# A change to a kernel

A Trainium2 kernel in raw Bass. Each change is traced through the code before it is run; then its result is given, and at the end why.

## The inputs

From the reference program:

~~~python
kernel_name = 'mk_decoder_preln_d4_seqx_r8_a0a6e4'
~~~

The reference program's inputs, by name, type and shape:

~~~text
x: float32 [16, 128, 128]
ctx_1024: float32 [16, 128, 128]
fside_SxS2_0: float32 [128, 128]
L0_attn_W_attn: float32 [128, 384]
L0_attn_W_proj: float32 [128, 128]
L0_xattn_ifgate_w: float32 [16, 384]
L0_xattn_ifgate_b: float32 [16]
L0_xattn_outnorm_w: float32 [128]
L0_ffn_w_gate: float32 [128, 8]
L0_ffn_w_noise: float32 [128, 8]
L0_ffn_Wd: float32 [8, 128, 64]
L0_ffn_bd: float32 [8, 64]
L0_ffn_Wu: float32 [8, 64, 128]
L0_ffn_bu: float32 [8, 128]
L1_attn_rotation_params: float32 [16, 8]
L1_attn_entangle_params: float32 [16, 8]
L1_xattn_ln_g: float32 [128]
L1_xattn_ln_b: float32 [128]
L1_xattn_cln_g: float32 [128]
L1_xattn_cln_b: float32 [128]
L1_xattn_Wq: float32 [128, 1024]
L1_xattn_Wkv: float32 [128, 128]
L1_xattn_Wo: float32 [1024, 128]
L1_xattn_Wff1: float32 [128, 1024]
L1_xattn_Wff2: float32 [512, 128]
L1_ffn_W1: float32 [512, 128]
L1_ffn_b1: float32 [512]
L1_ffn_W2: float32 [128, 512]
L1_ffn_b2: float32 [128]
L1_ffn_scale: float32 []
L2_attn_W_in: float32 [128, 512]
L2_attn_conv_w: float32 [256, 1, 4]
L2_attn_conv_b: float32 [256]
L2_attn_W_x: float32 [256, 96]
L2_attn_W_dt: float32 [64, 256]
L2_attn_b_dt: float32 [256]
L2_attn_A_log: float32 [256, 16]
L2_attn_D_param: float32 [256]
L2_attn_W_out: float32 [256, 128]
L2_xattn_W_q: float32 [128, 1024]
L2_xattn_W_k: float32 [128, 1024]
L2_xattn_W_v: float32 [128, 1024]
L2_xattn_W_out: float32 [1024, 128]
L2_xattn_b_out: float32 [128]
L2_ffn_w_gate: float32 [352, 128]
L2_ffn_w_up: float32 [352, 128]
L2_ffn_w_down: float32 [128, 352]
L3_attn_Wq: float32 [128, 512]
L3_attn_bq: float32 [512]
L3_attn_Wk: float32 [128, 512]
L3_attn_bk: float32 [512]
L3_attn_Wv: float32 [128, 512]
L3_attn_bv: float32 [512]
L3_attn_Wo: float32 [512, 128]
L3_attn_bo: float32 [128]
L3_attn_alpha: float32 [8, 64]
L3_attn_aug_param: float32 [1, 8, 64]
L3_attn_ln_scale: float32 [128]
L3_attn_ln_bias: float32 [128]
L3_xattn_w: float32 [1, 1, 128]
L3_xattn_u: float32 [1, 1, 128]
L3_ffn_gate_w: float32 [14, 128]
L3_ffn_w1: float32 [14, 128, 256]
L3_ffn_b1: float32 [14, 256]
L3_ffn_w2: float32 [14, 256, 128]
L3_ffn_b2: float32 [14, 128]
~~~

## The kernel

This version passes the check below. Parts that the changes do not touch are left out, as marked.

~~~python
from contextlib import ExitStack
import numpy as np
import concourse.bass as bass
from concourse import mybir
from concourse.alu_op_type import AluOpType as ALU
F32 = mybir.dt.float32
BF16 = mybir.dt.bfloat16
U32 = mybir.dt.uint32
I32 = mybir.dt.int32
ACT = mybir.ActivationFunctionType
AX = mybir.AxisListType
P = 128
NB = 16
D = 128
QUAD = 4
NQ = NB // QUAD
TOK = NB * P
QT = QUAD * P
# ... lines 19 to 71 left out
        self.nc, self.G, self.tag, self.stack, self.sems = nc, G, tag, ExitStack(), []
# ... lines 73 to 106 left out
def row_stats(nc, s, src, eps, twice=False):
    HALF = NB // 2
# ... lines 109 to 123 left out
        both, apart, spread, apart2 = (small[:, n, bs] for n in range(4))
# ... lines 125 to 151 left out
def variances(nc, dve, own, done, G, bs, eps, twice, link=None):
    st, both, apart, spread = (G.st[:, bs], *(G.spread[:, n, bs] for n in range(3)))
# ... lines 154 to 162 left out
    nc.vector.tensor_scalar(G.rs[:, bs], apart, 1.0 / D, eps, ALU.mult, ALU.add).then_inc(done, 1)
def scales(nc, pool, own, done, G, bs, eps, twice):
    rs, rs2, var, neg_half = G.rs[:, bs], G.rs2[:, bs], G.var[:, bs], G.neg_half[:, bs]
    power = nc.gpsimd.tensor_tensor(rs, rs, neg_half, ALU.pow)
    if not twice:
        power.then_inc(done, 1)
# ... lines 169 to 175 left out
    nc.gpsimd.tensor_tensor(rs, rs, rs2, ALU.mult).then_inc(done, 1)
def normal(ops, G, b):
    return ops.tensor_scalar(G.xn[:, b, :], G.x[:, b, :], G.mean[:, b:b + 1], G.rs[:, b:b + 1], ALU.subtract, ALU.mult)
def keep_clock(nc, G, bank, n):
    for _ in range(n):
        nc.tensor.matmul(G.ps[:, bank, :], G.ident_bf[:], G.mask_kq_bf[:].unsqueeze(1).broadcast_to([P, 4, P]), start=True, stop=True)
class Ahead:
    def __init__(self, nc, G, s, first=NB - QUAD, twice=False, eps=1e-5):
        self.nc, self.G, self.first, self.twice, self.eps = nc, G, first, twice, eps
# ... lines 185 to 187 left out
        G.begun = self
# ... lines 189 to 193 left out
    def scales(self, pool):
        pool.wait_ge(self.ready, 1)
        scales(self.nc, pool, self.own_pool, self.scaled, self.G, slice(0, self.first), self.eps, self.twice)
# ... lines 197 to 210 left out
class Rest:
    def __init__(self, nc, G, s, begun):
        self.nc, self.G, self.first, self.applied, self.twice, self.eps = nc, G, begun.first, begun.applied, begun.twice, begun.eps
# ... lines 214 to 216 left out
    def variances(self, dve):
        variances(self.nc, dve, self.own, self.ready, self.G, self.bs, self.eps, self.twice)
    def scales(self, pool):
        pool.wait_ge(self.ready, 1)
        scales(self.nc, pool, self.own_pool, self.scaled, self.G, self.bs, self.eps, self.twice)
    def share(self, b, me):
        return (b % QUAD == QUAD - 1) == bool(me)
    def early(self, eng, ops, me, q=None):
        for b in range(self.applied, self.first):
            if self.share(b, me) and q in (None, b // QUAD):
                normal(ops, self.G, b).then_inc(self.normed[me], 1)
    def late(self, eng, ops, me, q=None):
        eng.wait_ge(self.scaled, 1)
        for b in range(self.first, NB):
            if self.share(b, me) and q in (None, b // QUAD):
                normal(ops, self.G, b).then_inc(self.normed[me], 1)
    def wait_normed(self, pe, q):
        for me in range(2):
            after(pe, self.normed[me], sum(self.share(b, me) for b in range(self.applied, QUAD * (q + 1))))
class Lead:
    def __init__(self, nc, G, s, weights, banks, gT=None, bT=None):
        self.nc, self.G, self.weights, self.banks, self.gT, self.bT = nc, G, weights, banks, gT, bT
        self.spent, G.spent = G.spent, []
        for handle in G.cleared:
            nc.release_semaphore(handle)
        G.cleared = []
        begun, G.begun = G.begun, None
# ... lines 244 to 251 left out
        nc, G = self.nc, self.G
# ... lines 253 to 258 left out
    def scalar(self, act, q):
        nc, G = self.nc, self.G
        act.wait_ge(self.turned, q + 1)
        dst, bank = G.xnT[:, q * QUAD:(q + 1) * QUAD, :], heads4(G.ps[:, self.banks[q], :])
        if self.gT is None:
            nc.scalar.copy(dst, bank).then_inc(self.stored, 1)
        else:
            nc.scalar.activation(dst, bank, ACT.Identity, bias=self.bT, scale=self.gT).then_inc(self.stored, 1)
# ... lines 267 to 273 stand in the diff
        src, begun, G.begun = (lambda b: G.x[:, b, :]), G.begun, None
    first, G.started = not G.started, True
    spent, G.spent = G.spent, []
    for handle in G.cleared:
        nc.release_semaphore(handle)
    G.cleared = []
    with Scope(nc, G, f"ln_{tag}") as s:
        if begun is None:
            mean, rs, rstd, stats_of, rstd_of = row_stats(nc, s, src, eps, twice)
# ... lines 283 to 287 left out
        def _(sp):
            if first:
                load_rest(nc, G, sp)
            if fetch:
                for group in EARLY:
                    sp.wait_ge(G.loaded[group], 16)
                sp.dma_start(G.pack[fetch], G.aps[fetch]).then_inc(G.loaded[fetch], 16)
            clear_spent(nc, G, sp, spent)
            for group in (weights, *more) if weights else ():
                sp.wait_ge(G.loaded[group], 16)
        @block.vector
        def _(dve):
# ... lines 300 to 318 left out
            if also:
                dve.wait_ge(G.loaded[weights], 16)
                also(dve)
        @block.gpsimd
        def _(pool):
# ... lines 324 to 332 left out
            if also_pool:
                also_pool(pool)
        @block.tensor
        def _(pe):
            if first:
# ... lines 338 to 344 stand in the diff
                    rest.wait_normed(pe, q)
# ... lines 346 to 365 left out
def wide_attention(nc, G, cfg, gT=None, bT=None):
    U, DV, HALF = 2, 64, 4
    STEPS = NB * U
# ... lines 369 to 372 left out
    with Scope(nc, G, cfg.tag) as s:
# ... lines 374 to 386 left out
        (b_made, b_set, x_ready, p_made, q_set, k_set, v_set, scored, bias_added, maxed, exped, inverted, normed, turned,
         copied, summed, o_copied, out_made, added) = (s.sem(n) for n in (
             "b_made", "b_set", "x_ready", "p_made", "q_set", "k_set", "v_set", "scored", "bias_added", "maxed", "exped",
# ... lines 390 to 392 left out
        engine = {name: eng for name, _, _, _, eng in cfg.proj}
# ... lines 394 to 399 left out
        def due(D, late):
            found = [(name, D // U + ahead_of) for name, parity, late_, ahead_of, _ in cfg.proj if (parity, late_) == (D % U, late)]
            return [(name, b) for name, b in found if b < NB] if D < STEPS else []
        def finished(D):
            b = (D - 4) // U
            return b if D >= 4 and D % U == 0 and b < NB else None
        order = [(name, 0) for name in first]
        for D in range(STEPS + 3):
# ... lines 408 to 429 left out
        def _(pe):
# ... lines 431 to 448 left out
            def scores(D):
                b, u = D // U, D % U
                pe.wait_ge(q_set, U * b + u + 1)
                pe.wait_ge(k_set, U * b + u + 1 if own else b + 1)
# ... lines 453 to 469 left out
            def times_v(D):
                b, u = D // U, D % U
                pe.wait_ge(copied, 2 * D + 2)
                pe.wait_ge(v_set, U * b + u + 1 if own else b + 1)
# ... lines 474 to 486 left out
            def finish(b):
                pe.wait_ge(o_copied, U * (b + 1))
# ... lines 489 to 547 left out
        def _(act):
# ... lines 549 to 553 left out
            def exponentials(D, n):
# ... lines 555 to 561 left out
                ins.then_inc(exped, 1)
# ... lines 563 to 591 left out
        def _(dve):
            def maximum(D, n):
# ... lines 594 to 597 left out
                if cfg.bias:
                    values = biased[:, D % 2, n, :]
                    nc.vector.tensor_tensor(values, S_of(D, n), cfg.bias(D % U, n), ALU.add).then_inc(bias_added, 1)
# ... lines 601 to 606 left out
            def invert(D, n):
                dve.wait_ge(exped, 2 * D + n + 1)
                after(dve, normed, 2 * (D - 2) + n + 1)
                nc.vector.reciprocal(recip[:, D % 2, n, :], row_sum[:, D % 2, n, :]).then_inc(inverted, 1)
            def add(b):
                dve.wait_ge(out_made, b + 1)
                if cfg.b_out is not None and b % QUAD == 0:
                    dve.wait_ge(x_ready, b // QUAD + 1)
                nc.vector.tensor_tensor(G.x[:, b, :], G.x[:, b, :], ring("out", b)[:, 0:P], ALU.add).then_inc(added, 1)
                if ahead:
                    dve.wait_ge(added, b + 1)
                    ahead.stats(b)
# ... lines 619 to 679 left out
def narrow_attention(nc, G, tag, w=None, q_scale=None, prepare=None):
    H, DH, U, VP = 16, 8, 2, 32
    SCALE = DH ** -0.5
    STEPS = NB * U
    projected = w is not None
# ... lines 685 to 688 left out
    first, G.started = not G.started, True
    with Scope(nc, G, tag) as s:
# ... lines 691 to 713 left out
        Q, K, V, E = (slice(n * P, (n + 1) * P) for n in range(4))
        block = s.block()
        at = lambda t: (t // U, t % U)
        s_bank = lambda t: 2 * (t % 2)
# ... lines 718 to 728 left out
        def _(pe):
# ... lines 730 to 752 left out
            def turn(t):
                if projected:
                    pe.wait_ge(evened, t + 1)
                else:
                    pe.wait_ge(exped, t + 1)
# ... lines 758 to 783 left out
            def finish(b):
# ... lines 785 to 790 left out
                else:
                    pe.wait_ge(o_copied, U * (b + 1))
# ... lines 793 to 797 left out
            if projected:
                for _ in range(6):
                    nc.tensor.matmul(G.ps[:, O_BANK, 0:P], G.c["ident"], G.c["decay"], start=True, stop=True)
            lead.needs(pe)
            lead.tensor(pe, 0)
            if projected:
                project(0)
                pe.wait_ge(consts, 1)
                keep_clock(nc, G, O_BANK, 4)
            else:
                lead.tensor(pe, 1)
                keep_clock(nc, G, X_BANK, 10)
            for t in range(STEPS + OUT_LAG + 1):
                b, s_ = at(t)
                if t < STEPS:
                    scores(t)
                if not projected and t < OUT_LAG:
                    keep_clock(nc, G, X_BANK, 5)
# ... lines 816 to 819 left out
                if not projected and t < 2:
                    lead.tensor(pe, 2 + t)
# ... lines 822 to 827 stand in the diff
                        lead.wait(pe, NB - 1)
                    times_v(t - V_LAG)
                v = t - OUT_LAG
                if 0 <= v < STEPS and v % U == U - 1:
                    finish(v // U)
        @block.scalar
        def _(act):
            def take(b):
# ... lines 836 to 838 left out
                after(act, scored, U * (b - 1))
# ... lines 840 to 842 left out
                after(act, summed, U * (b - 3))
                heads = G.ps[:, X_BANK, V].rearrange("p (i j d) -> p j i d", i=4, j=4)
                nc.scalar.copy(v_heads[:, b % 4], heads).then_inc(p_taken, 1)
            def take_o(t):
                b, s_ = at(t)
                if projected:
                    if s_ == U - 1:
# ... lines 850 to 862 left out
            for t in range(STEPS + V_LAG + 1):
                b, s_ = at(t)
                if t < STEPS:
# ... lines 866 to 873 left out
                    ins.then_inc(exped, 1)
# ... lines 875 to 880 left out
                if V_LAG <= t < STEPS + V_LAG:
                    take_o(t - V_LAG)
        @block.vector
        def _(dve):
            def sums(t):
                dve.wait_ge(exped, t + 1)
# ... lines 887 to 900 left out
            def add(b):
                dve.wait_ge(out_made, b + 1)
                nc.vector.tensor_tensor(G.x[:, b, :], G.x[:, b, :], G.ps[:, X_BANK, E], ALU.add).then_inc(added, 1)
# ... lines 904 to 912 left out
            if prepare:
                lead.needs(dve)
                prepare(dve)
# ... lines 916 to 932 left out
            for t in range(STEPS + OUT_LAG + 1):
                b, s_ = at(t)
                if t < STEPS:
                    dve.wait_ge(scored, t + 1)
                    after(dve, exped, t - 1)
                    nc.vector.tensor_reduce(neg_max[:, t % 2, :], by_head(S_of(t), 8), AX.X, ALU.max, negate=True).then_inc(maxed, 1)
                if projected and 1 <= t < STEPS + 1:
                    sums(t - 1)
                if projected and t < 2:
                    lead.rest.late(dve, nc.vector, 0, t + 1 + t)
# ... lines 943 to 949 stand in the diff
                    dve.wait_ge(turned, v + 1)
                    after(dve, summed, v - 1)
                    if projected:
                        nc.vector.tensor_tensor(probsT[:, v % 2, :, :], by_head(T_all, 8),
                                                G.c["decay"].unsqueeze(1).broadcast_to([P, 8, P]), ALU.mult).then_inc(copied, 1)
                    else:
                        nc.vector.tensor_copy(probsT[:, v % 2, :, :], by_head(T_all, 8)).then_inc(copied, 1)
                v = t - OUT_LAG
# ... lines 958 to 963 stand in the diff
            def keys(b):
# ... lines 965 to 967 left out
                else:
                    lead.wait(pool, b)
                    source = G.xnT[:, b, :]
                after(pool, scored, U * (b - 1))
# ... lines 972 to 975 left out
                if not projected:
                    after(pool, summed, U * (b - 3))
# ... lines 978 to 985 left out
            for t in range(STEPS + OUT_LAG + 1):
                b, s_ = at(t)
                if projected and 0 < t <= STEPS:
# ... lines 989 to 996 left out
                if t == (STEPS if projected else DONE):
# ... lines 998 to 1004 left out
def l1_attn(nc, G):
    w = G.w["l1_attn"]
    with Scope(nc, G, "l1_attn_in") as s:
        q_scale = s.sb("q_scale", [P, 1])
        own = s.sem("own")
        def prepare(dve):
            nc.vector.scalar_tensor_tensor(q_scale[:], w["rot"], 8 ** -0.5, w["ent"], ALU.mult, ALU.mult).then_inc(own, 1)
            dve.wait_ge(own, 1)
        narrow_attention(nc, G, "l1_attn", q_scale=q_scale[:], prepare=prepare)
class Wkv:
    SCANS, PIECES = 4, 8
    def __init__(self, nc, G, s):
        self.nc, self.G, self.w = nc, G, G.w["l3_rwkv"]
# ... lines 1018 to 1031 left out
    def scalar(self, act, t):
        nc, G = self.nc, self.G
        if t == 0:
            act.wait_ge(G.loaded["ctxT"], 16)
# ... lines 1036 to 1039 left out
        quad = slice(t // 4 * QUAD, (t // 4 + 1) * QUAD)
        if t % 4 == 1:
            nc.scalar.activation(self.ek[:, quad, 1:1 + P], G.ctxT[:, quad, :], ACT.Exp).then_inc(self.ek_set, 1)
        else:
            nc.scalar.activation(self.cur[:, quad, :], G.ctxT[:, quad, :], ACT.Exp, bias=self.w["u"]).then_inc(self.cur_set, 1)
    def decay(self, pool):
        nc, keep = self.nc, self.keep
        for rows in (self.ek, self.ekv):
            nc.gpsimd.memset(rows[:, :, 0:1], 0.0)
            nc.gpsimd.memset(rows[:, :, 1 + P:2 + P], 0.0)
        link = Link(pool, self.zeroed)
        link(nc.gpsimd.memset(keep[:], 0.0))
        link(nc.gpsimd.memset(keep[:, :, 1:1 + P], 1.0))
        pool.wait_ge(self.ew_set, 1)
        flat = keep[:].rearrange("p b t -> p (b t)")
        nc.gpsimd.tensor_scalar(flat, flat, self.ew[:, 0:1], None, ALU.mult)
    def gpsimd(self, pool, t, wait_keys):
        nc, G = self.nc, self.G
        if t == 0:
            self.decay(pool)
        if t % 2 == 0 and 2 <= t <= 4 * NQ:
# ... lines 1061 to 1066 left out
            else:
                pool.wait_ge(self.cur_set, q + 1)
                nc.gpsimd.tensor_tensor(self.cur_v[:, quad, :], self.cur[:, quad, :], G.ctxT[:, quad, :], ALU.mult).then_inc(self.own_set, 1)
# ... lines 1070 to 1101 left out
        quad = slice(q * QUAD, (q + 1) * QUAD)
# ... lines 1103 to 1105 left out
        quad = slice(q * QUAD, (q + 1) * QUAD)
# ... lines 1107 to 1117 left out
def l1_xattn(nc, G):
# ... lines 1119 to 1127 left out
    LAST = NQ - 1
# ... lines 1129 to 1165 left out
            def add(q):
                dve.wait_ge(out_made, q + 1)
                x = G.x[:, q * QUAD:(q + 1) * QUAD, :]
                nc.vector.tensor_tensor(x, x, heads4(G.ps[:, OUT[q % 2], :]), ALU.add).then_inc(added, 1)
                dve.wait_ge(added, q + 1)
# ... lines 1171 to 1207 left out
        self.nc, self.G, self.w = nc, G, G.w["l2_mamba"]
# ... lines 1209 to 1220 left out
        nc, G = self.nc, self.G
# ... lines 1222 to 1224 left out
        nc, G, TAPS = self.nc, self.G, self.TAPS
# ... lines 1226 to 1231 left out
        nc, G = self.nc, self.G
# ... lines 1233 to 1236 left out
        nc, G, w, NS = self.nc, self.G, self.w, self.NS
# ... lines 1238 to 1253 left out
        nc, G = self.nc, self.G
# ... lines 1255 to 1266 left out
def l1_ffn(nc, G, kept):
# ... lines 1268 to 1270 left out
    with Scope(nc, G, "l1_ffn") as s:
# ... lines 1272 to 1315 left out
        def _(pe):
            def prepare(q):
# ... lines 1318 to 1407 left out
            def add(q):
                dve.wait_ge(out_made, q + 1)
                dve.wait_ge(biased, q + 1)
                x = G.x[:, q * QUAD:(q + 1) * QUAD, :]
                nc.vector.tensor_tensor(x, x, heads4(G.ps[:, OUT[q % 2], :]), ALU.add).then_inc(added, 1)
# ... lines 1413 to 1459 left out
def l2_xattn(nc, G):
    w = G.w["l2_xattn"]
    with Scope(nc, G, "l2_xattn_in") as s:
        bias = s.sb("bias", [P, 16, P])
        own = s.sem("own")
        def prepare(dve, u):
# ... lines 1466 to 1474 left out
def top_two(nc, dve, own, G, logits, top8, work, gates, n, nb=NB, link=None):
# ... lines 1476 to 1480 left out
    same, rank, more, keep = (work[:, j, :, :] for j in range(4))
# ... lines 1482 to 1496 left out
def l0_mlstm_and_moe(nc, G):
    wm = G.w["l0_moe"]
    E, CH = 8, 4
    w = G.w["l0_mlstm"]
    H, DH, CAP, EPS = 8, 16, 15.0, 5e-5
# ... lines 1502 to 1504 left out
    with Scope(nc, G, "l0_mlstm") as s:
# ... lines 1506 to 1520 left out
        decay = s.sb("decay", [P, 2, H, P])
# ... lines 1522 to 1527 left out
        (prepared, gates_made, gates_set, logs_set, own, own_pool, rows_set, floor_set, cols_turned,
         cols_set, spread, high_set, high_taken, split_set, q_ready, e_made, s_made, exped, multiplied, summed, o_copied,
         o_turned, o_read, squared, ms_set, rrms_set, evened, added, half_set) = (s.sem(n) for n in (
             "prepared", "gates_made", "gates_set", "logs_set", "own", "own_pool", "rows_set",
             "floor_set", "cols_turned", "cols_set", "spread", "high_set", "high_taken", "split_set", "q_ready",
             "e_made", "s_made", "exped", "multiplied", "summed", "o_copied", "o_turned", "o_read", "squared", "ms_set", "rrms_set",
# ... lines 1534 to 1548 left out
        (n_ready, n_scaled, n_normed, n_turned, n_stored, rated, less_set, less_exped, picked_set, gates_turned, gates_stored,
         m_blank, split3, made, relued, m_multiplied, out_made, m_added, c_normed, c_turned, c_stored) = (s.sem(n) for n in (
             "n_ready", "n_scaled", "n_normed", "n_turned", "n_stored", "rated", "less_set", "less_exped", "picked_set", "gates_turned",
             "gates_stored", "m_blank", "split3", "made", "relued", "m_multiplied", "out_made", "m_added", "c_normed", "c_turned",
             "c_stored"))
        context = G.ctx1.rearrange("p b (h d) -> p b h d", h=8)[:, :, :, 0:DH]
        def prepare(dve):
# ... lines 1556 to 1559 left out
            wg = w["wg"].rearrange("p (a g h) -> p a g h", a=3, g=2)
            fourfold = lambda a: a.unsqueeze(2).broadcast_to([P, 2, 4, H])
            steps = lambda a: a.rearrange("p g (k c) -> p g k c", c=40)[:, :, :, 0:H]
            nc.vector.tensor_copy(steps(wq[:]), fourfold(wg[:, 0, :, :]))
            nc.vector.tensor_tensor(steps(wkv[:]), fourfold(wg[:, 1, :, :]), fourfold(wg[:, 2, :, :]), ALU.add)
# ... lines 1565 to 1568 left out
        def prepare_split(dve):
# ... lines 1570 to 1574 left out
                nc.vector.memset(rows[R3:P, :], 0.0)
            nc.vector.tensor_copy(thrice[:], G.c["ident"].rearrange("p (q k) -> p q k", q=NQ).unsqueeze(2)
# ... lines 1577 to 1588 stand in the diff
        def _(pe):
            for gate in (1, 0):
                for k in range(4):
                    for weights_of, tokens in ((wq, G.xnT), (wkv, G.ctxT)):
                        for j in range(4):
                            mm = nc.tensor.matmul(G.ps[32 * j:32 * j + 32, G_BANK[gate], 0:P], weights_of[:, gate, 32 * k:32 * k + 32], tokens[:, 4 * j + k, :],
                                                  start=k == 0 and weights_of is wq, stop=k == 3 and weights_of is wkv, skip_group_check=True)
                mm.then_inc(gates_made, 1)
            def score(b):
                pe.wait_ge(q_ready, b // QUAD + 1)
                after(pe, multiplied, b)
                for r in range(4):
                    rows = slice(32 * r, 32 * r + 32)
                    mm = nc.tensor.matmul(G.ps[:, S_BANK[r], 0:2 * P], G.ctxT[rows, b, :],
                                          q_pair[rows, b, :, :], start=True, stop=True)
                if b == NB - 2:
# ... lines 1605 to 1614 stand in the diff
                    nc.tensor.matmul(G.ps[:, R_BANK, :], G.ident_bf[:], G.mask_kq_bf[:].unsqueeze(1).broadcast_to([P, 4, P]),
                                     start=True, stop=True)
            score(0)
            pe.wait_ge(gates_set, 1)
            keep_clock(6)
# ... lines 1620 to 1629 left out
            for part in range(2):
                for n in range(2):
                    keep_clock(2)
# ... lines 1633 to 1635 left out
            keep_clock(4)
            pe.wait_ge(floor_set, 1)
            nc.tensor.transpose(G.ps[:, 6, 0:P], floor_row[:], G.c["ident"]).then_inc(cols_turned, 1)
            def exponents(b):
                if b == 0:
                    pe.wait_ge(split_set, 2)
                after(pe, exped, b)
# ... lines 1643 to 1674 left out
            def turn_tokens(q):
                pe.wait_ge(n_normed, QUAD * (q + 1))
                pe.wait_ge(gates_stored, q)
                for j in range(QUAD):
                    mm = nc.tensor.transpose(G.ps[:, N_BANK, j * P:(j + 1) * P], G.xn[:, q * QUAD + j, :], G.c["ident"])
# ... lines 1680 to 1686 stand in the diff
            def turn_gates(q):
                pe.wait_ge(picked_set, q + 1)
# ... lines 1689 to 1694 left out
            def make(q, c):
                pe.wait_ge(n_stored, q + 1)
                pe.wait_ge(gates_stored, q + 1)
                if (q, c) == (0, 0):
                    pe.wait_ge(exped, NB)
# ... lines 1700 to 1702 left out
                nc.tensor.matmul(G.ps[:, bank, :], wm["wd"][:, c * P:(c + 1) * P], G.xnT[:, quad(q), :], start=True, stop=True)
                nc.tensor.matmul(G.ps[:, bank + 1, :], spread3[:, c * P:(c + 1) * P], gatesT3[:, q % 2, :], start=True, stop=True)\
                  .then_inc(made, 1)
            def give(q):
                pe.wait_ge(m_multiplied, CH * (q + 1))
                after(pe, m_added, q)
                for j in range(QUAD):
                    tok = slice(j * P, (j + 1) * P)
                    for c in range(CH):
                        nc.tensor.matmul(G.ps[:, Y_BANK, tok], gated[:, q % 2, c, tok], wm["wu"][:, c * P:(c + 1) * P],
# ... lines 1713 to 1723 left out
            for b in range(NB):
                exponents(b)
# ... lines 1726 to 1731 stand in the diff
            turn_gates(0)
            for q in range(NQ):
# ... lines 1734 to 1742 left out
                if q + 1 < NQ:
                    rate(q + 1)
# ... lines 1745 to 1749 left out
        def _(act):
# ... lines 1751 to 1778 left out
            def take_tokens(q):
                act.wait_ge(n_turned, q)
                nc.scalar.copy(G.xnT[:, quad(q), :], heads4(G.ps[:, N_BANK, :])).then_inc(n_stored, 1)
            for b in range(NB):
                act.wait_ge(e_made, b + 1)
                after(act, multiplied, b - 1)
                nc.scalar.activation(decay[:, b % 2, :, :].rearrange("p (k h) t -> p k (h t)", k=2), G.ps[:, 0:2, :],
                                     ACT.Exp).then_inc(exped, 1)
# ... lines 1787 to 1790 left out
            def exponentials(q):
                act.wait_ge(less_set, q + 1)
# ... lines 1793 to 1798 left out
            def relu(q, c):
                act.wait_ge(made, CH * q + c + 1)
                after(act, m_multiplied, CH * q + c - 1)
                nc.scalar.activation(hidden[:, c % 2, :], G.ps[:, M_BANK[c % 2], :], ACT.Relu, bias=wm["bd"][:, c:c + 1])\
                  .then_inc(relued, 1)
            def store_context(q):
                act.wait_ge(c_turned, q + 1)
                nc.scalar.activation(G.wkv[:, quad(q), :], heads4(G.ps[:, C_BANK, :]), ACT.Identity,
                                     bias=G.w["l1_xattn"]["cln_b"], scale=G.w["l1_xattn"]["cln_g"]).then_inc(c_stored, 1)
# ... lines 1808 to 1826 left out
        def _(dve):
# ... lines 1828 to 1869 left out
            def spreads(q):
                link.catch()
                variances(nc, dve, own, n_ready, G, quad(q), 1e-5, False, link)
            def normals(q):
                dve.wait_ge(n_scaled, q + 1)
# ... lines 1875 to 1884 stand in the diff
            def share(q):
                dve.wait_ge(less_exped, q + 1)
                link(nc.vector.tensor_tensor(gates[:], gates[:], weight[:], ALU.mult))
                link(nc.vector.tensor_reduce(total[:], gates[:], AX.X, ALU.add))
                link(nc.vector.reciprocal(total[:], total[:]))
                link(nc.vector.tensor_scalar(total[:], total[:], 0.5, None, ALU.mult))
                link(nc.vector.tensor_tensor(gates[:], gates[:], along(total[:], [P, QUAD, E]), ALU.mult))
                after(dve, gates_turned, q)
                for n in range(2):
                    link(nc.vector.tensor_copy(gates3[:, :, n, :], gates[:]))
                    link(nc.vector.tensor_tensor(gates[:], gates[:], gates3[:, :, n, :], ALU.subtract))
                nc.vector.tensor_copy(gates3[:, :, 2, :], gates[:]).then_inc(picked_set, 1)
# ... lines 1897 to 1901 left out
            def add(q):
                dve.wait_ge(out_made, q + 1)
                nc.vector.tensor_tensor(G.x[:, quad(q), :], G.x[:, quad(q), :], heads4(G.ps[:, Y_BANK, :]), ALU.add).then_inc(m_added, 1)
                dve.wait_ge(m_added, q + 1)
# ... lines 1906 to 1917 stand in the diff
                dve.wait_ge(s_made, b + 1)
                after(dve, summed, b - 1)
# ... lines 1920 to 1934 stand in the diff
            normals(1)
# ... lines 1936 to 1942 left out
            choose(1)
            close(PAIRS - 4)
            share(1)
            close(PAIRS - 3)
            spreads(2)
# ... lines 1948 to 1954 left out
            choose(2)
            close(PAIRS - 2)
            share(2)
            close(PAIRS - 1)
            spreads(3)
# ... lines 1960 to 1965 left out
            choose(3)
            for b in range(NB)[quad(0)]:
                ahead.stats(b)
            share(3)
# ... lines 1970 to 1984 left out
        def _(pool):
            nc.gpsimd.memset(minus_half[:], -0.5).then_inc(half_set, 1)
            for q in range(NQ):
# ... lines 1988 to 1992 left out
                nc.gpsimd.tensor_tensor(q_pair[:, quad(q), :, :], G.xnT[:, quad(q), :].unsqueeze(2).broadcast_to([P, QUAD, 2, P]),
# ... lines 1994 to 1998 left out
            link(nc.gpsimd.tensor_copy(bu_rest[:], full(G, "l0_moe", "bu")))
# ... lines 2000 to 2020 left out
def l2_mamba(nc, G, kept):
# ... lines 2022 to 2026 left out
    LAST = NQ * NS - 1
# ... lines 2028 to 2033 left out
    with Scope(nc, G, "l2_mamba") as s:
# ... lines 2035 to 2070 left out
        def _(pe):
# ... lines 2072 to 2081 left out
            def z_branch(q, half):
# ... lines 2083 to 2086 left out
                nc.tensor.matmul(G.ps[:, X_BANK[half], :], w["w_in"][:, (2 + half) * P:(3 + half) * P],
                                 G.xnT[:, q * QUAD:(q + 1) * QUAD, :], start=True, stop=True).then_inc(z_made, 1)
# ... lines 2089 to 2094 left out
            def x_step(q):
                for half in range(2):
                    mm = nc.tensor.matmul(G.ps[:, XD_BANK, :], w["w_x"][:, half * P:(half + 1) * P], xc[:, half, :, :],
                                          start=half == 0, stop=half == 1)
                mm.then_inc(xd_made, 1)
# ... lines 2100 to 2145 left out
            keep_clock(nc, G, 5, 5)
# ... lines 2147 to 2151 left out
            keep_clock(nc, G, 4, 6)
            x_bc(0, 1)
            x_bc(0, 0)
            x_step(0)
# ... lines 2156 to 2160 left out
            spread_c(0)
            for t in range(LAST + 1):
# ... lines 2163 to 2168 stand in the diff
                    add_state(t - 2, 0)
                if n >= 3 or (n == 0 and q > 0):
# ... lines 2171 to 2186 left out
                if q + 1 < NQ:
# ... lines 2188 to 2190 left out
                        convolve(q + 1, *order[first + 1])
                    if n == 10:
# ... lines 2193 to 2199 stand in the diff
                    if n == 13:
                        take_high(q + 1, 1)
# ... lines 2202 to 2204 left out
            keep_clock(nc, G, BC_BANK, 3)
            project_out(NQ - 1, 0)
            project_out(NQ - 1, 1)
            keep_clock(nc, G, BC_BANK, 6)
        @block.scalar
        def _(act):
# ... lines 2211 to 2232 left out
            def take_xd(q):
                act.wait_ge(xd_made, q + 1)
                after(act, dt_made, 2 * q)
                after(act, out_made, 2 * (q - 1))
                nc.scalar.copy(xd, G.ps[:, XD_BANK, :]).then_inc(xd_copied, 1)
# ... lines 2238 to 2241 left out
            def decay(t, half):
                q, n = at(t)
                act.wait_ge(tanh_set, 2 * q + half + 1)
                after(act, (h0_set, h1_set)[half], t)
                nc.scalar.activation(bank4(DA_BANK[half])[:, :, 1:], th[:, q % 2, half, :, 1:], ACT.Exp,
                                     scale=a_scale[:, half, n:n + 1], bias=a_bias[:, half, n:n + 1]).then_inc((dA0_set, dA1_set)[half], 1)
            def copy_b(t):
                if both_on_dve(t):
                    return
                act.wait_ge(b_made, t + 1)
                after(act, dBx1_pool, pool_fed(t) - 1)
                nc.scalar.copy(b_sb[:, pool_fed(t) % 2, :, :], bank4(B_BANK)).then_inc(b_copied, 1)
# ... lines 2254 to 2263 left out
            take_xd(0)
# ... lines 2265 to 2268 left out
            copy_b(0)
            act.wait_ge(zeroed, 1)
            decay(0, 0)
# ... lines 2272 to 2287 stand in the diff
                if n == 2:
                    branch_z(q, 1)
                    branch_z(q, 0)
                if q + 1 < NQ:
                    if n in (6, 9):
# ... lines 2293 to 2300 stand in the diff
        def _(dve):
            def step_size(q, half):
# ... lines 2303 to 2330 left out
            def scan(t, half):
                if half == 0:
                    dve.wait_ge(dBx0_set, t + 1)
                elif both_on_dve(t):
# ... lines 2335 to 2350 left out
            def add(q):
                dve.wait_ge(out_made, 2 * (q + 1))
                x = G.x[:, q * QUAD:(q + 1) * QUAD, :]
                nc.vector.tensor_tensor(x, x, bank4(OUT_BANK), ALU.add).then_inc(added, 1)
# ... lines 2355 to 2426 left out
def fp4(nc, link, src, out, work, small, done):
# ... lines 2428 to 2440 left out
    v.tensor_tensor(out, blocks(scaled), along(scale, [P, n, FP4]), ALU.mult).then_inc(done, 1)
def l2_ffn_and_l3(nc, G):
    wf, w, we = G.w["l2_ffn"], G.w["l3_attn"], G.w["l3_moe"]
    I, IC = 352, [(0, 128), (128, 128), (256, 96)]
    H, DH, CH = 8, 64, 4
    E, EC = 14, 2
    LAST = NQ - 1
    with Scope(nc, G, "l23") as s:
# ... lines 2449 to 2459 left out
        x_step = h_step[:, 0:QT]
        xqT = s.sb("xqT", [P, QT])
        decay = s.sb("decay", [P, CH])
# ... lines 2463 to 2482 left out
        both, apart, spread, mean, ve, rs = (small[:, n, :] for n in range(6))
# ... lines 2484 to 2501 left out
        nothing = s.sb("nothing", [P, D])
# ... lines 2503 to 2537 left out
        G.stored = True
# ... lines 2539 to 2555 left out
        quad = lambda q: slice(q * QUAD, (q + 1) * QUAD)
# ... lines 2557 to 2560 left out
        def _(sp):
            def load_rows(q):
                sp.wait_ge(scattered, 16 * 2 * QUAD * (q + 1))
                after(sp, rows_up, GROUPS * (q - 1))
                if q == 0:
                    sp.wait_ge(s_made, NQ)
# ... lines 2567 to 2597 left out
        def _(pe):
# ... lines 2599 to 2697 left out
            def attend(q):
# ... lines 2699 to 2710 left out
                mm.then_inc(s_made, 1)
# ... lines 2712 to 2754 left out
            def rate(q):
                pe.wait_ge(m_copied, q + 1)
                after(pe, less_max, q)
                after(pe, biased, q - 1)
                if q == 0:
                    pe.wait_ge(G.loaded["l3_moe"], 16)
                for j in range(QUAD):
                    mm = nc.tensor.matmul(G.ps[:, B_BANK, j * E:(j + 1) * E], G.xnT[:, q * QUAD + j, :], we["gate"], start=True, stop=True)
                mm.then_inc(rated, 1)
# ... lines 2764 to 2869 left out
        def _(act):
# ... lines 2871 to 2885 left out
            def take_attended(q):
                act.wait_ge(t_turned, q + 1)
                nc.scalar.copy(G.xnT[:, quad(q), :], heads4(G.ps[:, N_BANK, :])).then_inc(t_copied, 1)
# ... lines 2889 to 2905 left out
            def attend(q):
# ... lines 2907 to 2910 left out
                act.wait_ge(s_made, q + 1)
# ... lines 2912 to 2916 left out
                nc.scalar.activation(probs[:], probs[:], ACT.Exp, scale=DH ** -0.5).then_inc(exped, 1)
# ... lines 2918 to 2939 left out
            def take_tokens(q):
                act.wait_ge(m_turned, q + 1)
                nc.scalar.copy(G.xnT[:, quad(q), :], heads4(G.ps[:, M_BANK, :])).then_inc(m_copied, 1)
# ... lines 2943 to 2950 left out
            def choose(q, m):
                if m == 0:
                    act.wait_ge(owners_set, q + 1)
                    act.reg_load(numbers, owners[0:1, q, :])
                after(act, y_made, PAIRS * (q - 1) + (FIXED + m) // 2 + 1)
                e = act.snap(numbers[m], min_val=0, max_val=E - 1)
                nc.scalar.copy(chosen[:, m, :], we["experts"][:, bass.ds(e * X, X)]).then_inc(chosen_set, 1)
# ... lines 2958 to 2966 left out
            nc.scalar.activation(decay[:], w["alpha"], ACT.Sigmoid).then_inc(dec_set, 1)
# ... lines 2968 to 3008 left out
        def _(dve):
# ... lines 3010 to 3034 left out
            def scale_up(out_, scaled, scale, done):
                nc.vector.tensor_tensor(out_, blocks(scaled), along(scale, [P, scale.shape[1], FP4]), ALU.mult).then_inc(done, 1)
# ... lines 3037 to 3091 left out
            def spreads(q, ready):
                for b in range(NB)[quad(q)]:
                    link.note(nc.vector.bn_stats(G.st[:, b, :, :].rearrange("p a c -> p (a c)"), G.x[:, b, :]))
                link.catch()
                variances(nc, dve, own, ready, G, quad(q), 1e-5, False, link)
# ... lines 3097 to 3111 left out
            def shares(q):
                dve.wait_ge(exped, q + 1)
# ... lines 3114 to 3131 left out
            def below_max(q):
                dve.wait_ge(rated, q + 1)
# ... lines 3134 to 3360 left out
        def _(pool):
# ... lines 3362 to 3421 left out
            def fetch(q):
# ... lines 3423 to 3511 left out
def load_rest(nc, G, sp):
    for group in LAYOUT:
        if group == "l0_mlstm":
            sp.dma_start(G.ctxT[:], G.aps["ctxT"]).then_inc(G.loaded["ctxT"], 16)
            sp.dma_start(G.ctx1, G.aps["ctx1"]).then_inc(G.loaded["ctx1"], 16)
# ... lines 3517 to 3541 left out
        G = State()
        def sb(name, shape, dt=F32):
            return stack.enter_context(nc.sbuf_tensor(name, shape, dt))
        G.x = sb("x", [P, NB, D])
        G.xn = sb("xn", [P, NB, D])
        G.xnT = sb("xnT", [P, NB, P])
        G.ctxT = sb("ctxT", [P, NB, P])
        G.ctx1_flat = sb("ctx1", [P, NB * 8 * 17 + 16])
        G.ctx1 = G.ctx1_flat[:, 0:NB * 8 * 17].rearrange("p (b k) -> p b k", b=NB)
        G.odd_at = G.ctx1_flat[:, 0:TOK]
        G.wkv = sb("wkv", [P, NB, P])
        G.wkv_rows = G.ctxT
        G.aps, G.out = aps, out
        G.st = sb("st", [P, NB, 2, 3])
        G.spread = sb("spread", [P, 3, NB])
        G.mean, G.rs, G.rs2, G.var, G.neg_half = (sb(name, [P, NB]) for name in ("mean", "rs", "rs2", "var", "neg_half"))
        G.ones = sb("ones", [P, 512])
        G.ident_bf = sb("ident_bf", [P, P], BF16)
        G.rows3_bf = sb("rows3_bf", [P, 32], BF16)
        G.mask_qk_bf = sb("mask_qk_bf", [P, P], BF16)
        G.mask_kq_bf = sb("mask_kq_bf", [P, P], BF16)
# ... lines 3563 to 3576 left out
        G.c = G.w["const"]
        G.c["ones_row"] = G.ones[0:1, 0:P]
        G.ps = stack.enter_context(nc.psum_tensor("ps", [P, 8, 512], F32))
# ... lines 3580 to 3586 left out
def constants():
# ... lines 3588 to 3592 left out
    decay = np.where(back >= 0, values[np.clip(back, 0, P - 1)], 0.0)
# ... lines 3594 to 3617 left out
def laid_out(a):
    wa = a["L0_attn_W_attn"]
    L = {"const": constants()}
    L["l0_attn"] = dict(wq=wa[:, :128], wk=wa[:, 128:256], wv=wa[:, 256:], wo=heads_by_residue(a["L0_attn_W_proj"]))
    gates = a["L0_xattn_ifgate_w"]
    L["l0_mlstm"] = dict(wg=by_rows(gates.T), bias=np.tile(a["L0_xattn_ifgate_b"].reshape(2, 8), (1, NB)).T,
# ... lines 3624 to 3666 left out
def host_arrays(a):
# ... lines 3668 to 3672 left out
    ctx1 = np.ones((P, NB, 8, 17), np.float32)
# ... lines 3674 to 3686 left out
~~~

## The check

Each version is built for the chip and then run in the instruction-level simulator with its race detector on. The run must end, and the outputs must be finite and agree with the reference within bounds. A version can fail by a data race, a semaphore race, a deadlock, NaN or inf, wrong values, a read of memory that it has not written, or a refusal by the build. The simulator fills memory that was never written with NaN and refuses most reads of bytes that still belong to an earlier tile.

## Change 1, to the kernel above

~~~diff
--- before.py
+++ after.py
@@ -267,7 +267,7 @@
     def wait(self, eng, b):
         eng.wait_ge(self.stored, b // QUAD + 1)
 def layernorm(nc, G, tag, weights, src=None, outT=None, eps=1e-5, gT=None, bT=None, also=None, also_act=None,
-              also_pool=None, also_pe=None, fetch=None, more=(), twice=False):
+              also_pool=None, also_pe=None, fetch=None, more=(), twice=False, warm=False):
     outT = G.xnT if outT is None else outT
     begun = None
     if src is None:
@@ -338,7 +338,11 @@
                 pe.wait_ge(G.loaded["const"], 16)
             if also_pe:
                 also_pe(pe)
+            if warm:
+                keep_clock(nc, G, NQ, 4)
             for q in range(NQ):
+                if warm and q > 0:
+                    keep_clock(nc, G, NQ, 3)
                 if begun is None:
                     pe.wait_ge(normed, QUAD * (q + 1))
                 else:
@@ -822,6 +826,9 @@
                 if T_LAG <= t < STEPS + T_LAG:
                     if t == T_LAG:
                         lead.wait(pe, QUAD)
+                    if projected and t > STEPS:
+                        pe.wait_ge(exped, STEPS - 1)
+                        keep_clock(nc, G, s_bank(STEPS - 2), 4)
                     turn(t - T_LAG)
                 if V_LAG <= t < STEPS + V_LAG:
                     if t == V_LAG:
@@ -943,7 +950,7 @@
                 if projected and t == 0:
                     lead.rest.late(dve, nc.vector, 0, 2)
                 done = t - OUT_LAG
-                if projected and 0 <= done < STEPS and done % U == U - 1:
+                if projected and t < STEPS and 0 <= done < STEPS and done % U == U - 1:
                     add(done // U)
                 if T_LAG <= t < STEPS + T_LAG:
                     v = t - T_LAG
@@ -958,6 +965,8 @@
                 if 0 <= v < STEPS and v % U == U - 1:
                     if not projected:
                         normalize(v // U)
+                    elif t >= STEPS:
+                        add(v // U)
                     seen(v // U)
         @block.gpsimd
         def _(pool):
@@ -1577,12 +1586,12 @@
                                   .broadcast_to([P, NQ, 3, 32]))
             for n in range(2):
                 nc.vector.memset(minus[:, n, 0:32 * (n + 1)], 0.0)
-        layernorm(nc, G, "l0_mlstm", "l0_mlstm", more=("ctxT", "ctx1", "l0_moe", "l1_xattn"), also=prepare)
+        layernorm(nc, G, "l0_mlstm", "l0_mlstm", more=("ctxT", "ctx1", "l0_moe", "l1_xattn"), also=prepare, warm=True)
         ahead = Ahead(nc, G, s)
         c_mean, c_rs, c_rstd, c_stats, c_scales = row_stats(nc, s, lambda b: context[:, b, :, :], 1e-5)
         E_BANK, S_BANK, O_BANK, R_BANK, G_BANK = (0, 1), (2, 3, 4, 5), 6, 7, (6, 7)
         M_BANK, Y_BANK, N_BANK, C_BANK = (0, 2), 4, 5, 7
-        l_at = lambda q: G.ps[:, 2 if q == 0 else 6, 2 * P:2 * P + QUAD * E]
+        l_at = lambda q: G.ps[:, 1 if q == 0 else 6, 2 * P:2 * P + QUAD * E]
         quad = lambda q: slice(q * QUAD, (q + 1) * QUAD)
         block = s.block()
         @block.tensor
@@ -1605,10 +1614,6 @@
                     pe.wait_ge(n_normed, QUAD)
                     for j in range(QUAD):
                         mm = nc.tensor.transpose(G.ps[:, 4 + j // 2, (2 + j % 2) * P:(3 + j % 2) * P], G.xn[:, j, :], G.c["ident"])
-                if b == NB - 1:
-                    pe.wait_ge(n_stored, 1)
-                    for j in range(QUAD):
-                        mm = nc.tensor.matmul(l_at(0)[:, j * E:(j + 1) * E], G.xnT[:, j, :], wm["wg"], start=True, stop=True)
                 mm.then_inc(s_made, 1)
             def keep_clock(n):
                 for _ in range(n):
@@ -1680,7 +1685,10 @@
                 mm.then_inc(n_turned, 1)
             def rate(q):
                 pe.wait_ge(n_stored, q + 1)
-                pe.wait_ge(less_set, q)
+                if q == 0:
+                    pe.wait_ge(exped, NB)
+                else:
+                    pe.wait_ge(less_set, q)
                 for j in range(QUAD):
                     mm = nc.tensor.matmul(l_at(q)[:, j * E:(j + 1) * E], G.xnT[:, q * QUAD + j, :], wm["wg"], start=True, stop=True)
                 mm.then_inc(rated, 1)
@@ -1726,6 +1734,8 @@
                 if b > 0:
                     times_v(b - 1)
                     score(b)
+                if b == NB - 1:
+                    rate(0)
                 if b > 1:
                     turn(b - 2)
             times_v(NB - 1)
@@ -1875,10 +1885,7 @@
                 for b in range(NB)[quad(q)]:
                     normal(nc.vector, G, b).then_inc(n_normed, 1)
             def choose(q):
-                if q == 0:
-                    dve.wait_ge(s_made, NB)
-                else:
-                    dve.wait_ge(rated, q)
+                dve.wait_ge(rated, q + 1)
                 link(nc.vector.tensor_copy(logits[:].rearrange("p b e -> p (b e)"), l_at(q)))
                 top_two(nc, dve, own, G, logits[:], top8[:], work[:], gates[:], E, QUAD, link)
                 nc.vector.tensor_tensor(less[:], logits[:], along(top8[:, :, 0], [P, QUAD, E]), ALU.subtract).then_inc(less_set, 1)
@@ -1906,12 +1913,6 @@
             for b in range(NB):
                 if b == NB - 3:
                     normals(0)
-                if b == NB - 2:
-                    dve.wait_ge(s_made, b + 1)
-                    nc.vector.tensor_copy(G.xnT[:, quad(0), :].rearrange("p (n b) t -> p n (b t)", n=2), G.ps[:, 4:6, 2 * P:4 * P])\
-                      .then_inc(n_stored, 1)
-                if b == NB - 1:
-                    choose(0)
                 if b >= 4 and b % 2 == 0:
                     normalize((b - 4) // 2)
                 dve.wait_ge(exped, b + 1)
@@ -1920,15 +1921,21 @@
                 nc.vector.tensor_tensor(weights[:, b % 2, :, :].rearrange("p (r i) t -> p r (i t)", r=4), G.ps[:, 2:6, 0:2 * P],
                                         decay[:, b % 2, :, :].rearrange("p (r i) t -> p r (i t)", r=4), ALU.mult)\
                   .then_inc(multiplied, 1)
+                if b == NB - 4:
+                    spreads(0)
+                if b == NB - 2:
+                    nc.vector.tensor_copy(G.xnT[:, quad(0), :].rearrange("p (n b) t -> p n (b t)", n=2), G.ps[:, 4:6, 2 * P:4 * P])\
+                      .then_inc(n_stored, 1)
+                if b == NB - 1:
+                    choose(0)
                 if b >= 5 and b % 2 == 1:
                     moments((b - 5) // 2)
+                if b == NB - 1:
+                    share(0)
                 if b >= 9 and b % 2 == 1:
                     close((b - 9) // 2)
-                if b == 11:
-                    spreads(0)
                 if b > 1:
                     normal_context(b - 2)
-            share(0)
             spreads(1)
             normalize(PAIRS - 2)
             gate(0, 0)
@@ -2163,6 +2170,8 @@
                 q, n = at(t)
                 if t < LAST:
                     spread_b(t + 1)
+                if n == 12 and q + 1 < NQ:
+                    x_step(q + 1)
                 if t < 2:
                     lead.tensor(pe, 2 + t)
                 if n == 3:
@@ -2193,7 +2202,6 @@
                         x_bc(q + 1, 1)
                     if n == 11:
                         x_bc(q + 1, 0)
-                        x_step(q + 1)
                     if n == 12:
                         take_high(q + 1, 0)
                         steps(q + 1, 0)
@@ -2272,16 +2280,18 @@
             copy_c(0)
             for t in range(LAST + 1):
                 q, n = at(t)
+                if t < LAST:
+                    copy_b(t + 1)
+                decay(t, 1)
                 if q + 1 < NQ:
                     if n in (12, 13):
                         take_high(q + 1, n - 12)
                     if n == 14:
                         take_bc(q + 1)
                 if t < LAST:
-                    copy_b(t + 1)
-                decay(t, 1)
-                if t < LAST:
                     decay(t + 1, 0)
+                    if n == 12 and q + 1 < NQ:
+                        take_xd(q + 1)
                     copy_c(t + 1)
                 if t < 2:
                     lead.scalar(act, 2 + t)
@@ -2293,8 +2303,6 @@
                         branch_x(q + 1, {6: 1, 9: 0}[n])
                     if n in (7, 9):
                         tangent_x({7: 1, 9: 0}[n])
-                    if n == 11:
-                        take_xd(q + 1)
                     if n in (12, 13):
                         tanh(q + 1, n - 12)
         @block.vector
~~~

### Trace

1. Hunks in order.
- layernorm: new `warm` flag. The PE writes bank `NQ` = 4 before each quad.
- narrow_attention PE: `keep_clock` into `s_bank(STEPS - 2)` = bank 0, behind `exped` ≥ 31.
- narrow_attention DVE: `add` for t ≥ STEPS moves to the end of the trip.
- l0_mlstm: calls layernorm with `warm=True`. `l_at(0)` moves from bank 2 to bank 1, columns 256 to 287.
- `score`: the logit matmuls of b = 15 are removed. `rate(0)` replaces them, waiting on `n_stored` ≥ 1 and `exped` ≥ 16 and incrementing `rated`.
- `choose`: waits `rated` ≥ q + 1.
- DVE loop: `spreads(0)` moves from b = 11 to b = 12. The xnT copy (banks 4 and 5, columns 256 to 511) and `choose(0)` move behind the multiply of their trip. `share(0)` moves into b = 15.
- l2_mamba: `x_step(q + 1)` moves from n = 11 to the top of n = 12. `take_xd` moves to n = 12. `copy_b` and `decay(t, 1)` go ahead of `take_high`/`take_bc`.

2. Warm matmuls in layernorm. Operands are `G.ident_bf` and `G.mask_kq_bf`, both SBUF BF16, writing 4 × 128 = 512 fp32 columns, one bank. The l0_attn stage before it already calls the same function with the same operands, so they are set. The banks used by the layernorm transposes are in left-out lines; bank 4 lies just past q = 0..3, but the printed lines do not settle it. No failure shown.

3. narrow_attention tail. STEPS = 32. At t = 33 the PE waits `exped` ≥ 31, so the exponential of step 30 is done. Step 30 used the pair starting at `2 * (30 % 2)` = 0. The exponential follows the maximum of that step on the DVE, and step 31 lives in banks 2 and 3. The keep-clock write to bank 0 therefore meets no score reader. The bank of `T_all` is not printed.

4. Moved `add`. For t < STEPS nothing changes. For t ≥ STEPS, v = t - OUT_LAG equals `done`, so each block is added once, and `seen(v // U)` still follows it. Each `add` waits on `out_made` for its own block. Counts of `added` are unchanged.

5. Count of `rated`. Formerly quad 0 gave no increment and `choose(q)` waited q. Now `rate(0)` gives 1, and `choose(0..3)` waits 1..4, against `rate(0)` in the b = 15 trip and `rate(q + 1)` for q = 0..2. Sums match. `s_made` still gets one increment per score, because `mm` at b = 15 is the last score matmul.

6. Can `rate(0)` hang? It needs `exped` = 16. The ACT exponential of b = 15 needs `e_made` 16, from `exponents(15)` earlier on the PE in the same trip, and `multiplied` ≥ 14. It also needs `n_stored` = 1, which the DVE gives in trip 14 after a multiply waiting only on `s_made` 15. No cycle in these.

7. Bank 1 for the logits. The last ACT read of banks 0:2 is the exponential of b = 15, closed by `pe.wait_ge(exped, NB)`. The next writer is `make(0, 0)`, bank 0 plus bank 1; it waits `gates_stored` ≥ 1, which follows `picked_set` from `share(0)`, which comes after `choose(0)` read the logits. Ordered on both sides.

8. The xnT copy: who writes banks 4 and 5 around it? `score(14)` writes S_BANK 2..5 columns 0:256, then transposes into banks 4 and 5 columns 256:512, then increments `s_made` to 15. The DVE waits `s_made` ≥ 15 before the multiply of b = 14, and the copy now follows. Its data is therefore ready, and the dropped wait is covered.

9. The next PE write of these banks is `score(15)`. Its guards: `pe.wait_ge(q_ready, 15 // 4 + 1)` = 4, and `after(pe, multiplied, 15)`. The multiplies of b = 0..14 give 15, so the wait is met when multiply 14 completes. Before the change the copy stood ahead of multiply 14 in the DVE queue, so the increment came behind it. Now the order is multiply 14 `.then_inc(multiplied, 1)`, then the copy `.then_inc(n_stored, 1)`. `multiplied` = 15 says nothing about the copy.

10. Does another wait hold `score(15)`? `exponents(15)` waits `exped` ≥ 15; the ACT needs `multiplied` 13 for that trip. `times_v(14)` precedes the score; its lines are left out, but its natural input is multiply 14, not the copy. `turn(12)` comes after score 14, and works on an older block. The only printed PE wait on `n_stored` is in `rate(0)`, after `score(15)`. The removed block's `pe.wait_ge(n_stored, 1)` also stood behind the score matmuls.

11. So the PE may write banks 4 and 5, columns 0:256, on all partitions, while the DVE reads banks 4 and 5, columns 256:512. Bytes are disjoint. The Trainium skill's page on PSUM says two engines in one bank × quadrant at once raise a collision even on disjoint columns, and asks for guards by bank. This pair is unordered.

12. `spreads(0)` at b = 12. `close(1)` runs at b = 11 and completes blocks 2 and 3, so the statistics of quad 0 exist. `normals(0)` at b = 13 waits `n_scaled` ≥ 1 from the pool. `score(14)` waits `n_normed` ≥ 4, and DVE trip 13 supplies it without needing score 14. Closed.

13. `share(0)` in trip 15 waits `less_exped` ≥ 1, while `close(3)` and `normal_context(13)` stand behind it. The ACT order around `exponentials(0)` is left out, so a hang is neither shown nor excluded.

14. Mamba. PE at n = 12 runs `x_step` before `take_high(q + 1, 0)` and `steps(q + 1, 0)`. The ACT runs `take_high`, `decay(t + 1, 0)`, then `take_xd` on `xd_made` ≥ q + 2. `x_step` is already issued at the top of the trip, so it does not depend on these. `take_xd` also precedes `tanh(q + 1, 0)`. Which semaphores `take_high` waits on is not printed. `x_step` reads `xc`, set before `x_bc(q + 1, 0)` at n = 11 in the same queue order as before.

15. Weighing. Counts, the move to bank 1 and the late adds appear sound. The xnT copy has lost the ordering that `multiplied` gave it, and `score(15)` can enter banks 4 and 5 during the read. The expected first failure is a PSUM bank conflict in l0_mlstm. The chief doubt is whether the left-out lines of `times_v` hold a wait on the copy, or whether disjoint columns escape the detector.

Verdict before the run: it fails with a data race (chance of passing: 24 in 100).

### Result

The version failed with a data race.

~~~text
PsumBankConflict: PSUM bank conflict (core 0): PE WRITE(ps) and the earlier DVE READ(ps) both use PSUM bank 4, partitions 0-31, and nothing orders them: the earlier instruction is DVE instruction #357 and engine PE is only synchronized with DVE instructions through #356.
Prior Instruction I-3772 : DVE TensorCopy out=[dt.float32@xnT_set:[[2048, 128], [1, 512]]] in=[dt.float32@ps_set+2304:[[4096, 128], [512, 2], [1, 256]]]  update:S[l0_mlstm_n_stored]++1
Current Instruction I-2999 :  PE Matmult out=[dt.float32@ps_set+2048:[[4096, 128], [1, 256]]] in=[dt.float32@l0_mlstm_q_pair_set+265984:[[4096, 32], [1, 256]], dt.float32@ctxT_set+132992:[[2048, 32], [1, 128]]] start_tensor_calc=True stop_tensor_calc=True tile_size=(32, 128) tile_position=(64, 0) 
~~~

## Trying a fix

Step 9 found it. DVE #357 is the copy reading columns 256 to 511 of banks 4 and 5; #356 is multiply 14, where `multiplied` stops. `score(15)` writes bank 4 unordered. It needs `n_stored` ≥ 1, which keeps the multiply first.

~~~diff
--- before.py
+++ after.py
@@ -1607,4 +1607,6 @@
                 pe.wait_ge(q_ready, b // QUAD + 1)
                 after(pe, multiplied, b)
+                if b == NB - 1:
+                    pe.wait_ge(n_stored, 1)
                 for r in range(4):
                     rows = slice(32 * r, 32 * r + 32)
~~~

The copy alone supplies the first `n_stored`, so `score(15)` now enters banks 4 and 5 after its read. The copy needs only `s_made` 15 and `exped` 15, both fed ahead of `score(15)`, so the wait closes no cycle and no count changes. The remaining risk is a fault hidden so far: `share(0)` waits for `less_exped` ahead of `close(3)`, and the Mamba and narrow tail changes rest partly on left-out lines. Chance of passing: 77 in 100.

The patched version passed the check.

The pass confirms that waiting for `n_stored` orders the copy before `score(15)`. This cures the fault and gives up only the overlap of the copy with that score, banks 2 and 3 included. The forecast's "needs only `s_made` 15 and `exped` 15" is false: `after(dve, summed, b - 1)` adds a wait for 13. The other hunks were not tested alone, and the patched version was not run on a chip.

## Why change 1 failed

The deciding rule comes from the message and from the Trainium skill's page on PSUM: two engines may not access one bank × 32-partition quadrant at once, even in disjoint columns. Before the change, the copy stood ahead of the multiply of its trip, whose increment then covered it. That page measures wrong read data and status 1004 on trn2, so an overlap on a chip could give wrong values. This kernel on a chip: not run.

The trace in hindsight. The forecast was right, and steps 9 and 11 decided it. Two side statements are false, though neither changes the forecast. Step 6 says that the multiply of b = 14 waits only on `s_made` 15, but the printed lines also have `dve.wait_ge(exped, b + 1)` and `after(dve, summed, b - 1)`. Step 10 says that the only printed PE wait on `n_stored` is in `rate(0)`, but `make` also has `pe.wait_ge(n_stored, q + 1)`; that wait too comes after `score(15)`, so it gives no protection.

Step 10 left open whether unseen lines of `times_v` held a wait on the copy. The message closes that, and it closes the doubt in step 15 about disjoint columns as well.

Step 2 took l0_attn to have set the keep-clock operands. Steps 2, 3, 13 and 14 rested partly on left-out lines, such as the transpose banks, `T_all`, the ACT order and where `xc` is set. The patched version keeps those edits and passes, which settles them for the simulator only.

To carry over. When a PSUM read is moved behind the instruction whose increment frees the bank, check that the next access by another engine to that bank × quadrant, in any columns, is ordered after the read: by the read's own increment, or by a later one that covers it.
